# A change to a kernel

A Trainium2 kernel in raw Bass. Each change is traced through the code before it is run; then its result is given, and at the end why.

## The inputs

The reference program's inputs, by name, type and shape:

~~~text
L0_attn_resid_pre: float32 [4, 1024, 256]
L0_attn_W_Q: float32 [16, 256, 128]
L0_attn_W_K: float32 [16, 256, 128]
L0_attn_W_V: float32 [16, 256, 128]
L0_attn_W_O: float32 [16, 128, 256]
L0_attn_b_Q: float32 [16, 128]
L0_attn_b_K: float32 [16, 128]
L0_attn_b_V: float32 [16, 128]
L0_attn_b_O: float32 [256]
L0_ffn_wq_gate: int32 [704, 256]
L0_ffn_s_gate: float32 [704]
L0_ffn_wq_up: int32 [704, 256]
L0_ffn_s_up: float32 [704]
L0_ffn_wq_down: int32 [256, 704]
L0_ffn_s_down: float32 [256]
~~~

## The kernel

This version passes the check below. Parts that the changes do not touch are left out, as marked.

~~~python
from contextlib import ExitStack
import concourse.bass as bass
from concourse import mybir
ALU = mybir.AluOpType
ACT = mybir.ActivationFunctionType
AX_X = mybir.AxisListType.X
F32 = mybir.dt.float32
F32R = mybir.dt.float32r
BF16 = mybir.dt.bfloat16
I32 = mybir.dt.int32
P = 128
BATCH, SEQ, DM = 4, 1024, 256
HEADS, DH = 16, 128
HID = 704
TILES = SEQ // P
KD = DM // P
PAIRS = HEADS // 2
ITER_HEADS = 4
ITERS = HEADS // ITER_HEADS
SLOTS = ITER_HEADS * TILES
HALF = SEQ // 2
HT = -(-HID // P)
HT_AT = [min(P * t, HID - P) for t in range(HT)]
EPS_LN = 1e-5
EPS_ATTN = 1e-6
ZERO_POINT = 128.0
# ... lines 27 to 44 stand in the diff
def tile_chunks(tile):
    blocks = tile % TILES + 1
    at = chunks_until(tile) - CHUNKS[tile % TILES]
    return [(at + c, 4 * c, min(4, blocks - 4 * c)) for c in range(CHUNKS[tile % TILES])]
def pj_at(slot, last):
    if slot < 0 or slot % TILES >= 4 or (last and slot >= SLOTS - TILES):
        return None
    head = slot // TILES + 1
    return 4 * head + slot % TILES, head, slot % TILES
def vp_at(slot, last):
    if slot < 0 or slot % TILES not in (4, 6) or (last and slot >= SLOTS // 2):
        return None
    head = slot // TILES
# ... lines 58 to 66 stand in the diff
        def ps(name, shape, dt=F32):
            return ctx.enter_context(nc.psum_tensor(name, shape, dt))
        def sem(name):
            return ctx.enter_context(nc.semaphore(name))
# ... lines 71 to 74 left out
        wqkv = sb("wqkv", [P, 2, 2, KD, 3, 2 * DH], F32R)
        wo = sb("wo", [P, 2, 2, 2, DM], F32R)
        v_sb = sb("v_sb", [P, 2, 2, TILES, 2 * DH], F32R)
        qk = sb("qk", [P, 2, 2, 2, SEQ], F32R)
        wt = sb("wt", [P, 2, 2, TILES, 2 * P], F32R)
# ... lines 80 to 85 stand in the diff
        bias_sb = sb("bias_sb", [P, 2, BIAS_W])
        bo_sb = sb("bo_sb", [P, DM])
        sdn_sb = sb("sdn_sb", [P, DM])
        sgu_sb = sb("sgu_sb", [P, 2, HT])
# ... lines 90 to 95 left out
        rinv = sb("rinv", [P, 2 * TILES])
        stats = sb("stats", [P, TILES, 6])
        mv = sb("mv", [P, TILES, 2])
        rstd = sb("rstd", [P, 2, TILES])
        xn = e_sb[:, :, :].rearrange("p a n -> p (a n)")[:, 0:TILES * DM].rearrange("p (t d) -> p t d", d=DM)
        v_flat = v_sb[:, :, :, :, :].rearrange("p a b t n -> p a (b t n)")
        qk_flat = qk[:, :, :, :, :].rearrange("p a b c n -> p a (b c n)")
# ... lines 103 to 121 stand in the diff
        ln_aggr = sem("ln_aggr")
        ln_var = sem("ln_var")
        ln_std = sem("ln_std")
        ln_rstd = sem("ln_rstd")
        xn_ready = sem("xn_ready")
# ... lines 127 to 134 stand in the diff
        cos_done = sem("cos_done")
        sin_done = sem("sin_done")
        rot_done = sem("rot_done")
        qk_hi = sem("qk_hi")
        qk_lo = sem("qk_lo")
        vp_ready = sem("vp_ready")
        vraw_ready = sem("vraw_ready")
        v_hi = sem("v_hi")
        v_lo = sem("v_lo")
# ... lines 144 to 147 left out
        negmax_ready = sem("negmax_ready")
        exp_ready = sem("exp_ready")
        w_ready = sem("w_ready")
        sum_done = sem("sum_done")
        tp_ready = sem("tp_ready")
        wt_hi = sem("wt_hi")
        wt_lo = sem("wt_lo")
        z_ready = sem("z_ready")
        z_hi = sem("z_hi")
        z_lo = sem("z_lo")
        den_ready = sem("den_ready")
        rinv_ready = sem("rinv_ready")
# ... lines 160 to 166 stand in the diff
        h_hi = sem("h_hi")
        h_lo = sem("h_lo")
        dn_ready = sem("dn_ready")
# ... lines 170 to 192 stand in the diff
        @block.sync
        def _(sp):
            for dst, src in ((id_sb[:, :], ident), (cos_t[:, :], rope_cos), (sin_t[:, :], rope_sin),
# ... lines 196 to 228 stand in the diff
                r = c % RAW_RING
                for h in range(2):
                    sp.dma_start(swp[64 * h:64 * h + 64, r, :], raw[64 - 64 * h:128 - 64 * h, r, :])\
                        .then_inc(swap_in[r], 16)
            def slot(s, it, g, last):
# ... lines 234 to 266 stand in the diff
                    sp.dma_start(out[bass.ds(b, 1), HALF * c:HALF * (c + 1), :].rearrange("a (t p) d -> p (a t) d", p=P),
# ... lines 268 to 277 stand in the diff
                for n, (a, c) in enumerate(((0, 0), (0, 1), (1, 0))):
                    last = nc.tensor.matmul(dst, stat[a], mov[c], start=start and n == 0, stop=stop and n == 2,
                                            skip_group_check=not check)
                return last
            bank_user = [None]
            def wait_bank():
                if bank_user[0]:
                    pe.wait_ge(*bank_user[0])
# ... lines 286 to 302 left out
            def scores(tile, it):
                head, i = tile // TILES, tile % TILES
# ... lines 305 to 314 left out
            def transposes(tile, it):
                i = tile % TILES
                order = [i] + list(range(i)) if i % 2 else list(range(i + 1))
                pe.wait_ge(w_ready, it * SLOTS + tile + 1)
                for n, first, count in tile_chunks(tile):
                    pe.wait_ge(wt_lo, it * ITER_CHUNKS + n + 1)
                    for j in range(count):
                        k = order[first + j]
                        last = nc.tensor.transpose(tp[:, n % TP_RING, P * j:P * (j + 1)],
                                                   e_sb[:, tile % E_RING, P * k:P * (k + 1)], id_sb[:, :])
                    last.then_inc(tp_ready, 1)
            def weigh_values(pr, it):
                head, p = pr // 4, pr % 4
# ... lines 328 to 334 stand in the diff
                                   [wt[:, pr % 2, q, s, :] for q in range(2)], s == 0, s == 2 * p + 1)
# ... lines 336 to 369 stand in the diff
                    half, k = n // KD, n % KD
                    if k == 0:
                        pe.wait_ge(xn_ready, ln * 2 + half + 1)
                    pe.wait_ge(lt_lo, ln * 4 + n + 1)
# ... lines 374 to 377 left out
            def gate_up(u, b):
                c, h = u // HT, u % HT
                pe.wait_ge(h_ready, b * 2 * HT + u + 1)
# ... lines 381 to 386 left out
            def down(u, b):
                c, h = u // HT, u % HT
                rows = slice(P * h - HT_AT[h], P)
                pe.wait_ge(h_lo, b * 2 * HT + u + 1 + GU_RING)
# ... lines 391 to 397 left out
                if h == HT - 1:
                    last.then_inc(dn_ready, 1)
            pe.wait_ge(const_in, 16 * CONSTS)
# ... lines 401 to 430 stand in the diff
                down(2 * HT - 1, b)
        @block.scalar
# ... lines 433 to 443 stand in the diff
                act.wait_ge(rot_done, n + 1)
                at = 2 * DH + 2 * (head % 2) + c % 2
                nc.scalar.activation(raw[:, c % 2, :], mb[:, :], ACT.Identity,
                                     bias=bias_sb[:, head // 2 % 2, at:at + 1]).then_inc(raw_ready, 1)
            def qk_high(n, c, ring):
                act.wait_ge(rot_done, n + 1 + RAW_RING)
                copy(qk[:, ring, c % 2, 0, HALF * (c // 2):HALF * (c // 2 + 1)], swp[:, c % 2, :]).then_inc(qk_hi, 1)
            def v_high(n, ring, unit):
                act.wait_ge(vraw_ready, n + 1)
                copy(v_sb[:, ring, 0, 2 * unit:2 * unit + 2, :], vraw[:, :, :]).then_inc(v_hi, 1)
            def signs(tile, it):
                keys = P * (tile % TILES + 1)
                act.wait_ge(score_ready, it * SLOTS + tile + 1)
                nc.scalar.activation(sg[:, tile % E_RING, 0:keys], sc[:, tile % 2, 0:keys], ACT.Sign).then_inc(sign_ready, 1)
            def exps(tile, it):
                keys = P * (tile % TILES + 1)
# ... lines 460 to 501 stand in the diff
                    if c < 4:
                        raw_out(b * 64 + c, c, 0)
# ... lines 504 to 518 stand in the diff
                    nc.scalar.activation(raw[:, u % 2, :], sc[:, u % 2, 0:512], ACT.Silu,
                                         scale=sgu_sb[:, 0, u % HT:u % HT + 1]).then_inc(silu_ready, 1)
                silu(0)
                for u in range(2 * HT):
                    if u + 1 < 2 * HT:
                        silu(u + 1)
                    act.wait_ge(h_ready, b * 2 * HT + u + 1 + GU_RING)
                    copy(h_hl[0][:, u % HT, :], swp[:, u % 2, :]).then_inc(h_hi, 1)
        @block.vector
        def _(dve):
            def low(dst, whole, high):
                return nc.vector.tensor_tensor(dst, whole, high.bitcast(F32), ALU.subtract)
# ... lines 531 to 543 stand in the diff
                    nc.vector.bn_stats(stats[:, t, :], src[:, t, :]).then_inc(ln_stat, 1)
                dve.wait_ge(ln_stat, ln * TILES + TILES)
                take_waits(dve)
                for t in range(TILES):
                    nc.vector.bn_aggr(mv[:, t, :], stats[:, t, :]).then_inc(ln_aggr, 1)
                dve.wait_ge(ln_aggr, ln * TILES + TILES)
                nc.vector.tensor_scalar(rstd[:, 0, :], mv[:, :, 1], EPS_LN, None, ALU.add).then_inc(ln_var, 1)
                dve.wait_ge(ln_std, ln + 1)
                nc.vector.reciprocal(rstd[:, 0, :], rstd[:, 1, :]).then_inc(ln_rstd, 1)
                dve.wait_ge(ln_rstd, ln + 1)
# ... lines 554 to 558 left out
                for n in range(2 * KD):
                    half, k = n // KD, n % KD
                    dve.wait_ge(lt_hi, ln * 4 + n + 1)
                    at = slice(HALF * half, HALF * (half + 1))
# ... lines 563 to 568 left out
            def qk_low(n, c, ring):
                dve.wait_ge(qk_hi, n + 1)
                at = slice(HALF * (c // 2), HALF * (c // 2 + 1))
                low(qk[:, ring, c % 2, 1, at], swp[:, c % 2, :], qk[:, ring, c % 2, 0, at]).then_inc(qk_lo, 1)
            def v_bias(n, ring):
                dve.wait_ge(vp_ready, n + 1)
                dve.wait_ge(v_lo, n + 1)
                for j in range(2):
                    last = nc.vector.tensor_tensor(vraw[:, j, :], mb[:, 256 * j:256 * (j + 1)], bias_sb[:, ring, 0:2 * DH], ALU.add)
                last.then_inc(vraw_ready, 1)
            def maxima(tile, it):
                i = tile % TILES
                n, keys, ring = it * SLOTS + tile, P * (i + 1), tile % E_RING
                dve.wait_ge(sign_ready, n + 1)
                diag = sg[:, ring, P * i:keys]
                nc.vector.tensor_tensor(diag, diag, mask_sb[:, :], ALU.mult).then_inc(sign_masked, 1)
                dve.wait_ge(sign_masked, n + 1)
                take_waits(dve)
                nc.vector.tensor_tensor_reduce(e_sb[:, ring, 0:keys], sc[:, tile % 2, 0:keys], sg[:, ring, 0:keys],
                                               SCORE_SCALE, 0.0, ALU.mult, ALU.max, row_max[:, i:i + 1]).then_inc(abs_ready, 1)
                dve.wait_ge(abs_ready, n + 1)
                nc.vector.tensor_scalar(neg_max[:, i:i + 1], row_max[:, i:i + 1], -1.0, None, ALU.mult).then_inc(negmax_ready, 1)
            def sums(tile, it):
                keys = P * (tile % TILES + 1)
                dve.wait_ge(w_ready, it * SLOTS + tile + 1)
                nc.vector.tensor_reduce(row_sum[:, tile % 16:tile % 16 + 1], e_sb[:, tile % E_RING, 0:keys], AX_X, ALU.add,
                                        apply_absolute_value=True).then_inc(sum_done, 1)
            def accumulate(pr, it):
                n, at = it * ITER_PAIRS + pr, 2 * pr % 16
                dve.wait_ge(sum_done, it * SLOTS + 2 * pr + 2)
                nc.vector.tensor_scalar(den[:, at:at + 2], row_sum[:, at:at + 2], EPS_ATTN, None, ALU.add).then_inc(den_ready, 1)
                dve.wait_ge(den_ready, n + 1)
                nc.vector.reciprocal(rinv[:, at:at + 2], den[:, at:at + 2]).then_inc(rinv_ready, 1)
                dve.wait_ge(rinv_ready, n + 1)
                dve.wait_ge(wo_ready, n + 1)
                dve.wait_ge(acc_done, n + 1)
                for j in range(2):
                    row = acc[:, 2 * (pr % 4) + j, :]
# ... lines 607 to 642 stand in the diff
                    last = nc.vector.tensor_tensor(acc[:, t, :], xn[:, t, :], bo_sb[:, :], ALU.add)
# ... lines 644 to 666 stand in the diff
                    nc.vector.scalar_tensor_tensor(swp[:, u % 2, :], sc[:, u % 2, 512:1024], sgu_sb[:, 1, u % HT:u % HT + 1],
                                                   raw[:, u % 2, :], ALU.mult, ALU.mult).then_inc(h_ready, 1)
                def output(c):
                    dve.wait_ge(dn_ready, b * 2 + c + 1)
                    for j in range(2):
                        n = b * 4 + 2 * c + j
                        dve.wait_ge(y_done, n + 1)
                        for k in range(2):
                            last = nc.vector.tensor_tensor(vraw[:, k, :], tp[:, j, 256 * k:256 * (k + 1)], sdn_sb[:, :], ALU.mult)
# ... lines 676 to 682 left out
                for u in range(HT + 2, 2 * HT):
                    hidden(u)
# ... lines 685 to 695 stand in the diff
                nc.gpsimd.tensor_tensor(raw[:, c % 2, :], raw[:, c % 2, :], cos_t[:, HALF * (c // 2):HALF * (c // 2 + 1)],
                                        ALU.mult).then_inc(cos_done, 1)
            def rotate_add(n, c):
                pool.wait_ge(cos_done, n + 1)
                pool.wait_ge(sin_done, n + 1)
                nc.gpsimd.tensor_tensor(swp[:, c % 2, :], swp[:, c % 2, :], raw[:, c % 2, :], ALU.add).then_inc(rot_done, 1)
            def v_low(n, ring, unit):
                pool.wait_ge(v_hi, n + 1)
                at = slice(2 * unit, 2 * unit + 2)
                nc.gpsimd.tensor_tensor(v_sb[:, ring, 1, at, :], vraw[:, :, :], v_sb[:, ring, 0, at, :].bitcast(F32),
                                        ALU.subtract).then_inc(v_lo, 1)
            def weights(tile, it):
                keys = P * (tile % TILES + 1)
                pool.wait_ge(exp_ready, it * SLOTS + tile + 1)
# ... lines 710 to 717 stand in the diff
                    rotate_cos(it * (ITER_PJ // 2) + n // 2 + 1, c)
                    rotate_add(it * ITER_PJ + n, c)
                vp = vp_at(s - 2, last)
# ... lines 721 to 738 stand in the diff
                    nc.gpsimd.tensor_tensor(h_hl[1][:, u % HT, :], swp[:, u % 2, :], h_hl[0][:, u % HT, :].bitcast(F32),
                                            ALU.subtract).then_inc(h_lo, 1)
def kernel(L0_attn_resid_pre, L0_attn_W_Q, L0_attn_W_K, L0_attn_W_V, L0_attn_W_O, L0_attn_b_Q, L0_attn_b_K, L0_attn_b_V,
# ... lines 742 to 753 left out
    w_attn = np.concatenate([qkv.reshape(PAIRS, P, QKV_W), w_o.reshape(PAIRS, P, WO_W)], axis=2)
# ... lines 755 to 763 left out
    w_gu = np.stack([gate, up], axis=1).transpose(2, 0, 1, 3).reshape(P, GU_W)
    hidden = np.concatenate([np.arange(a, a + P) for a in HT_AT])
    w_dn = np.asarray(L0_ffn_wq_down).T[hidden].reshape(HT, P, DM).transpose(1, 0, 2).reshape(P, DN_W)
# ... lines 767 to 780 left out
~~~

## The check

Each version is built for the chip and then run in the instruction-level simulator with its race detector on. The run must end, and the outputs must be finite and agree with the reference within bounds. A version can fail by a data race, a semaphore race, a deadlock, NaN or inf, wrong values, a read of memory that it has not written, or a refusal by the build. The simulator fills memory that was never written with NaN and refuses most reads of bytes that still belong to an earlier tile. The race detector takes semaphore waits and drains, with what follows from them, as order. Queue order serves between TensorE's matmuls and transposes, except in the row-tile case below; on another engine it does not order a compute instruction's write after an earlier compute instruction's read, whatever the distance. It also counts as data races, when nothing orders them, two engines on one PSUM bank and 32-partition quadrant, reads included; two matmuls from different row tiles of one tiling mode into one bank and quadrant; and two Pool instructions in which different Q7 cores both read or both write the same 16 partitions, the cores being counted from each operand's start partition. A wait on an engine's compute instruction covers its earlier compute instructions. Most reads of SBUF or PSUM bytes last written under another tensor's name are refused, padding included.

## Change 1, to the kernel above

~~~diff
--- before.py
+++ after.py
@@ -27,18 +27,23 @@
 SCORE_SCALE = float(DH) ** -0.5
 QKV_W = KD * 3 * 2 * DH
 WO_W = 2 * DM
-PAIR_W = QKV_W + WO_W
+W_CHUNK = WO_W
+W_CHUNKS = (QKV_W + WO_W) // W_CHUNK
 GU_W = KD * 2 * HID
 DN_W = HT * DM
 BIAS_W = 2 * DH + 4
+FIRST_SLOT = 5
 CHUNKS = [-(-(i + 1) // 4) for i in range(TILES)]
 CHUNKS_BEFORE = [sum(CHUNKS[:i]) for i in range(TILES)]
 HEAD_CHUNKS = sum(CHUNKS)
 ITER_CHUNKS = HEAD_CHUNKS * ITER_HEADS
 ITER_PAIRS = SLOTS // 2
 ITER_PJ = 4 * ITER_HEADS
+ITER_WS = 2 * W_CHUNKS
+LAST_SLOT = FIRST_SLOT + SLOTS - 1
 ITER_VP = 2 * ITER_HEADS
 SCORE_RING, TP_RING, Z_RING, RAW_RING, VRAW_RING, GU_RING, ACC_RING, Y_RING = 2, 2, 1, 2, 1, 2, 4, 1
+WS_RING, FW_RING = 2, 4
 E_RING = 4
 def chunks_until(tile):
     return (tile // TILES) * HEAD_CHUNKS + CHUNKS_BEFORE[tile % TILES] + CHUNKS[tile % TILES]
@@ -58,9 +63,6 @@
     pair, unit = head // 2 + 1, 2 * (head % 2) + (slot % TILES - 4) // 2
     return 4 * pair + unit, pair, unit
 def build(nc, x, w_attn, biases, bo, rope_cos, rope_sin, mask, w_gu, w_dn, s_gu, s_dn, ident, out):
-    w_split = nc.dram_tensor("w_split", (PAIRS, P, 2 * PAIR_W), F32, kind="Internal").ap()
-    gu_split = nc.dram_tensor("gu_split", (P, 2 * GU_W), F32, kind="Internal").ap()
-    dn_split = nc.dram_tensor("dn_split", (P, 2 * DN_W), F32, kind="Internal").ap()
     with ExitStack() as ctx:
         def sb(name, shape, dt=F32):
             return ctx.enter_context(nc.sbuf_tensor(name, shape, dt))
@@ -80,6 +82,7 @@
         zt = sb("zt", [P, 2, 2, 2 * P], F32R)
         raw = sb("raw", [P, RAW_RING, HALF])
         swp = sb("swp", [P, RAW_RING, HALF])
+        w_stage = sb("w_stage", [P, WS_RING, W_CHUNK])
         vraw = sb("vraw", [P, 2, 2 * DH])
         e_sb = sb("e_sb", [P, E_RING, SEQ])
         sg = sb("sg", [P, E_RING, SEQ], BF16)
@@ -103,19 +106,23 @@
         gu_hl = [x_[:, 0, 0:GU_W].rearrange("p (k m n) -> p k m n", k=KD, m=2) for x_ in (v_flat, qk_flat)]
         h_hl = [x_[:, 1, 0:HT * HALF].rearrange("p (h n) -> p h n", h=HT) for x_ in (qk_flat, v_flat)]
         dn_hl = [wt[:, 0, q, 1:1 + HT, :] for q in range(2)]
-        stage = [[qk_flat[:, k // 2, (k % 2) * 2048 + 1024 * q:(k % 2) * 2048 + 1024 * (q + 1)] for q in range(2)]
-                 for k in range(4)]
+        fw_stage = [e_sb[:, 2, :], e_sb[:, 3, :], raw[:, :, :].rearrange("p a n -> p (a n)"),
+                    swp[:, :, :].rearrange("p a n -> p (a n)")]
+        fw = [(w_gu[:, HID * j:HID * (j + 1)], [gu_hl[q][:, j // 2, j % 2, :] for q in range(2)]) for j in range(2 * KD)]
+        half_dn = DN_W // 2
+        fw += [(w_dn[:, half_dn * j:half_dn * (j + 1)],
+                [dn_hl[q][:, HT // 2 * j:HT // 2 * (j + 1), :].rearrange("p h n -> p (h n)") for q in range(2)])
+               for j in range(2)]
         sc = ps("sc", [P, SCORE_RING, SEQ])
         tp = ps("tp", [P, TP_RING, 512])
         zp = ps("zp", [P, 512])
         mb = ps("mb", [P, 512])
         const_in = sem("const_in")
         passed = sem("passed")
-        prep_in = [sem(f"prep_in{k}") for k in range(3)]
-        prep_int = sem("prep_int")
-        prep_hi = sem("prep_hi")
-        prep_lo = sem("prep_lo")
-        prep_out = [sem(f"prep_out{k}") for k in range(4)]
+        ws_in = [sem(f"ws_in{k}") for k in range(WS_RING)]
+        ws_hi = sem("ws_hi")
+        ws_lo = sem("ws_lo")
+        bias_in = [sem(f"bias_in{k}") for k in range(2)]
         x_in = sem("x_in")
         acc_init = sem("acc_init")
         ln_stat = sem("ln_stat")
@@ -127,8 +134,6 @@
         lt_ready = sem("lt_ready")
         lt_hi = sem("lt_hi")
         lt_lo = sem("lt_lo")
-        wqkv_in = [sem(f"wqkv_in{k}") for k in range(2)]
-        wo_in = [sem(f"wo_in{k}") for k in range(2)]
         pj_ready = sem("pj_ready")
         raw_ready = sem("raw_ready")
         swap_in = [sem(f"swap_in{k}") for k in range(RAW_RING)]
@@ -160,7 +165,9 @@
         wo_ready = sem("wo_ready")
         acc_done = sem("acc_done")
         zero_done = sem("zero_done")
-        ffw_in = [sem(f"ffw_in{k}") for k in range(3)]
+        fw_in = [sem(f"fw_in{k}") for k in range(FW_RING)]
+        fw_hi = sem("fw_hi")
+        fw_lo = sem("fw_lo")
         gu_ready = sem("gu_ready")
         silu_ready = sem("silu_ready")
         h_ready = sem("h_ready")
@@ -170,23 +177,18 @@
         y_scaled = sem("y_scaled")
         y_done = sem("y_done")
         y_out = sem("y_out")
-        HALF_W = PAIR_W // 2
-        prep = [(w_attn[m, :, j * HALF_W:(j + 1) * HALF_W], HALF_W, False,
-                 [w_split[m, :, q * PAIR_W + j * HALF_W:q * PAIR_W + (j + 1) * HALF_W] for q in range(2)])
-                for m in range(PAIRS) for j in range(2)]
-        prep += [(w_gu[:, j * HID:(j + 1) * HID], HID, True,
-                  [gu_split[:, q * GU_W + j * HID:q * GU_W + (j + 1) * HID] for q in range(2)])
-                 for j in range(2 * KD)]
-        DN_C = DN_W // 2
-        prep += [(w_dn[:, j * DN_C:(j + 1) * DN_C], DN_C, True,
-                  [dn_split[:, q * DN_W + j * DN_C:q * DN_W + (j + 1) * DN_C] for q in range(2)])
-                 for j in range(2)]
-        ints_before = [sum(c[2] for c in prep[:n + 1]) for n in range(len(prep))]
         CONSTS = 7
-        def w_pair(m):
-            row = w_split[m:m + 1, :, :] if isinstance(m, int) else w_split[bass.ds(m, 1), :, :]
-            row = row.rearrange("a p n -> (a p) n").rearrange("p (q n) -> p q n", q=2)
-            return row[:, :, 0:QKV_W], row[:, :, QKV_W:PAIR_W]
+        def w_target(ring, chunk, part):
+            if chunk == W_CHUNKS - 1:
+                return wo[:, ring, part].rearrange("p h n -> p (h n)")
+            return wqkv[:, ring, part].rearrange("p k m n -> p (k m n)")[:, W_CHUNK * chunk:W_CHUNK * (chunk + 1)]
+        def w_split_at(slot):
+            if slot < FIRST_SLOT:
+                return None
+            for chunk, at in enumerate((8, 10, 12, 20)):
+                if slot >= at and (slot - at) % (2 * TILES) == 0:
+                    return (slot - at) // (2 * TILES), chunk
+            return None
         def take_waits(eng):
             eng.sem_inc(passed, 1)
         block = ctx.enter_context(nc.Block())
@@ -196,33 +198,20 @@
                              (bo_sb[:, :], bo),
                              (sdn_sb[:, :], s_dn), (sgu_sb[:, :, :], s_gu), (mask_sb[:, :], mask)):
                 sp.dma_start(dst, src).then_inc(const_in, 16)
-            def prep_store(n):
-                sp.wait_ge(prep_lo, n + 1)
-                for q in range(2):
-                    sp.dma_start(prep[n][3][q], stage[n % 4][q][:, 0:prep[n][1]].bitcast(F32))\
-                        .then_inc(prep_out[n % 4], 16)
-            for n, (src, width, is_int, _) in enumerate(prep):
-                if n >= 3:
-                    sp.wait_ge(prep_lo, n - 2)
-                dst = e_sb[:, n % 3, 0:width]
-                sp.dma_start(dst.bitcast(I32) if is_int else dst, src).then_inc(prep_in[n % 3], 16)
-                if n >= 2:
-                    prep_store(n - 2)
-            prep_store(len(prep) - 2)
-            prep_store(len(prep) - 1)
-            for k in range(4):
-                sp.wait_ge(prep_out[k], 32 * len(range(k, len(prep), 4)))
-            def load_wqkv(m, ring):
-                sp.dma_start(wqkv[:, ring].rearrange("p q k m n -> p q (k m n)").bitcast(F32), w_pair(m)[0])\
-                    .then_inc(wqkv_in[ring], 16)
+            def load_weights(n, m, chunk, ring):
+                at, size = W_CHUNK * chunk, W_CHUNK
+                sp.wait_ge(ws_lo, n + 1)
+                src = w_attn[m:m + 1, :, at:at + size] if isinstance(m, int) else w_attn[bass.ds(m, 1), :, at:at + size]
+                take_waits(sp)
+                sp.dma_start(w_stage[:, ring, :], src.rearrange("a p n -> (a p) n")).then_inc(ws_in[ring], 16)
+            def load_biases(m, ring):
                 src = biases[m:m + 1, :, :] if isinstance(m, int) else biases[bass.ds(m, 1), :, :]
-                sp.dma_start(bias_sb[:, ring, :], src.rearrange("a p n -> (a p) n")).then_inc(wqkv_in[ring], 16)
-            def load_wo(m, ring):
-                sp.dma_start(wo[:, ring].rearrange("p q h n -> p q (h n)").bitcast(F32), w_pair(m)[1])\
-                    .then_inc(wo_in[ring], 16)
+                sp.dma_start(bias_sb[:, ring, :], src.rearrange("a p n -> (a p) n")).then_inc(bias_in[ring], 16)
+            sp.dma_start(xn, x[0, :, :].rearrange("(t p) d -> p t d", p=P)).then_inc(x_in, 16)
             for m in range(2):
-                load_wqkv(m, m)
-                load_wo(m, m)
+                load_biases(m, m)
+                for chunk in range(W_CHUNKS):
+                    load_weights(W_CHUNKS * m + chunk, m, chunk, chunk % WS_RING)
             def swap(n, c):
                 sp.wait_ge(raw_ready, n + 1)
                 sp.wait_ge(qk_lo, n + 1)
@@ -234,33 +223,35 @@
                 pj = pj_at(s - 1, last)
                 if pj:
                     swap(it * ITER_PJ + pj[0], pj[2])
-                if s % (2 * TILES) == 6 and s < SLOTS:
-                    k = s // (2 * TILES)
-                    sp.wait_ge(raw_ready, it * ITER_PJ + 4 * (2 * k + 2))
-                    take_waits(sp)
-                    load_wqkv(k if last else g * 2 + k + 2, k % 2)
-                if s % (2 * TILES) == 1 and s > 1:
-                    k = s // (2 * TILES) - 1
-                    sp.wait_ge(wo_ready, it * ITER_PAIRS + 8 * (k + 1))
-                    take_waits(sp)
-                    load_wo(k if last else g * 2 + k + 2, k % 2)
+                ws = w_split_at(s + 2)
+                if ws and not (last and s + 2 > LAST_SLOT):
+                    k, chunk = ws
+                    m = k if last else g * 2 + k + 2
+                    if chunk == 0:
+                        sp.wait_ge(raw_ready, it * ITER_PJ + 4 * (2 * k + 2))
+                        take_waits(sp)
+                        load_biases(m, k % 2)
+                    load_weights(it * ITER_WS + W_CHUNKS * (k + 2) + chunk, m, chunk, chunk % WS_RING)
             with sp.Fori(0, BATCH) as b:
-                sp.dma_start(xn, x[bass.ds(b, 1), :, :].rearrange("a (t p) d -> p (a t) d", p=P)).then_inc(x_in, 16)
                 for c in range(4):
                     swap(b * 64 + c, c)
-                for s in range(2):
+                for s in range(FIRST_SLOT):
                     slot(s, b * ITERS, None, False)
                 with sp.Fori(0, ITERS - 1) as g:
-                    for s in range(2, SLOTS + 2):
+                    for s in range(FIRST_SLOT, FIRST_SLOT + SLOTS):
                         slot(s, b * ITERS + g, g, False)
-                for s in range(2, SLOTS + 2):
+                for s in range(FIRST_SLOT, LAST_SLOT + 1):
                     slot(s, b * ITERS + ITERS - 1, None, True)
-                sp.wait_ge(wo_ready, b * 64 + 64)
-                for q in range(2):
-                    sp.dma_start(gu_hl[q].rearrange("p k m n -> p (k m n)").bitcast(F32),
-                                 gu_split[:, q * GU_W:(q + 1) * GU_W]).then_inc(ffw_in[q], 16)
-                sp.dma_start(wt[:, 0, :, 1:1 + HT, :].rearrange("p q h n -> p q (h n)").bitcast(F32),
-                             dn_split.rearrange("p (q n) -> p q n", q=2)).then_inc(ffw_in[2], 16)
+                    if s == SLOTS + 1:
+                        sp.wait_ge(tp_ready, b * ITERS * ITER_CHUNKS + ITERS * ITER_CHUNKS)
+                        sp.wait_ge(sum_done, b * ITERS * SLOTS + ITERS * SLOTS)
+                        for n in range(FW_RING):
+                            src = fw[n][0]
+                            sp.dma_start(fw_stage[n][:, 0:src.shape[1]].bitcast(I32), src).then_inc(fw_in[n], 16)
+                for n in range(FW_RING, len(fw)):
+                    src = fw[n][0]
+                    sp.wait_ge(fw_lo, b * len(fw) + n - FW_RING + 1)
+                    sp.dma_start(fw_stage[n % FW_RING][:, 0:src.shape[1]].bitcast(I32), src).then_inc(fw_in[n % FW_RING], 16)
                 for c in range(2):
                     sp.wait_ge(y_done, b * 4 + 2 * c + 2 + Y_RING)
                     take_waits(sp)
@@ -268,10 +259,10 @@
                                  acc[:, 4 * c:4 * c + 4, :]).then_inc(y_out, 16)
                 sp.wait_ge(y_out, b * 32 + 32)
                 take_waits(sp)
+                sp.dma_start(xn, x[bass.ds((b + 1) % BATCH, 1), :, :].rearrange("a (t p) d -> p (a t) d", p=P))\
+                    .then_inc(x_in, 16)
             sp.wait_ge(y_out, 16 * 2 * BATCH)
-            for k in range(2):
-                sp.wait_ge(wqkv_in[k], 32 * (1 + BATCH * ITERS))
-                sp.wait_ge(wo_in[k], 16 * (1 + BATCH * ITERS))
+            sp.wait_ge(x_in, 16 * (BATCH + 1))
         @block.tensor
         def _(pe):
             def product(dst, stat, mov, start=True, stop=True, check=True):
@@ -328,7 +319,7 @@
                 pe.wait_ge(wt_lo, it * ITER_CHUNKS + chunks_until(2 * pr + 1) + TP_RING)
                 if p == 0 and head % 2 == 0:
                     pe.wait_ge(v_lo, it * ITER_VP + 2 * head + 4 + VRAW_RING)
-                pe.wait_ge(z_lo, it * ITER_PAIRS + pr + 1)
+                pe.wait_ge(acc_done, it * ITER_PAIRS + pr + ACC_RING)
                 for s in range(2 * p + 2):
                     key = 2 * p + 1 if s == 0 else s - 1
                     last = product(zp[:, 0:256], [v_sb[:, head // 2 % 2, q, key, DH * (head % 2):DH * (head % 2 + 1)] for q in range(2)],
@@ -336,34 +327,32 @@
                 last.then_inc(z_ready, 1)
             def project_out(pr, it):
                 head = pr // 4
-                pe.wait_ge(z_lo, it * ITER_PAIRS + pr + 1 + Z_RING)
-                wait_bank()
+                pe.wait_ge(z_lo, it * ITER_PAIRS + pr + 1)
                 if pr % 8 == 0:
-                    pe.wait_ge(wo_in[head // 2 % 2], it * 16 + 16)
+                    pe.wait_ge(ws_lo, it * ITER_WS + W_CHUNKS * (head // 2 + 1) + WS_RING)
                 for j in range(2):
-                    last = product(mb[:, 256 * j:256 * (j + 1)], [zt[:, pr % 2, q, P * j:P * (j + 1)] for q in range(2)],
+                    last = product(zp[:, 256 * j:256 * (j + 1)], [zt[:, pr % 2, q, P * j:P * (j + 1)] for q in range(2)],
                                    [wo[:, head // 2 % 2, q, head % 2, :] for q in range(2)])
                 last.then_inc(wo_ready, 1)
-                bank_user[0] = (acc_done, it * ITER_PAIRS + pr + 1 + ACC_RING)
             def slot(s, it, last):
+                if s >= 1 and not (last and s - 1 >= SLOTS):
+                    transposes(s - 1, it)
                 if not (last and s + 2 >= SLOTS):
                     scores(s + 2, it)
-                if s % 2 and s >= 3:
-                    project_out((s - 3) // 2, it)
-                if s % 2 == 0 and s >= 2:
-                    weigh_values((s - 2) // 2, it)
-                if not (last and s >= SLOTS):
-                    transposes(s, it)
+                if s % 2 and s >= 3 and not (last and s - 3 >= SLOTS):
+                    weigh_values((s - 3) // 2, it)
+                if s % 2 == 0 and s >= 4 and not (last and s - 4 >= SLOTS):
+                    project_out((s - 4) // 2, it)
                 pj, vp = pj_at(s, last), vp_at(s, last)
                 if pj:
                     n, head, c = pj
                     if c == 0 and head % 2 == 0:
-                        pe.wait_ge(wqkv_in[head // 2 % 2], it * 32 + 32 * (head // 4 + 1))
+                        pe.wait_ge(ws_lo, it * ITER_WS + W_CHUNKS * (head // 2 + 1) - 1 + WS_RING)
                     project_qk(it * ITER_PJ + n, head // 2 % 2, head % 2, c)
                 if vp:
                     n, pair, unit = vp
                     if unit == 0:
-                        pe.wait_ge(wqkv_in[pair % 2], it * 32 + 32 * (pair // 2 + 1))
+                        pe.wait_ge(ws_lo, it * ITER_WS + W_CHUNKS * (pair + 1) - 1 + WS_RING)
                     project_v(it * ITER_VP + n, pair % 2, unit)
             def norm_transposes(ln):
                 for n in range(2 * KD):
@@ -401,30 +390,29 @@
             with pe.Fori(0, BATCH) as b:
                 norm_transposes(b * 2)
                 pe.wait_ge(lt_lo, b * 8 + 4 + TP_RING)
-                pe.wait_ge(wqkv_in[0], b * 128 + 32)
+                pe.wait_ge(ws_lo, b * (ITERS * ITER_WS) + W_CHUNKS - 1 + WS_RING)
                 bank_user[0] = None
                 for c in range(4):
                     project_qk(b * 64 + c, 0, 0, c)
                     project_v(b * 32 + c, 0, c)
                 for tile in range(2):
                     scores(tile, b * ITERS)
-                for s in range(2):
+                for s in range(FIRST_SLOT):
                     slot(s, b * ITERS, False)
                 with pe.Fori(0, ITERS - 1) as g:
                     it = b * ITERS + g
-                    bank_user[0] = (raw_ready, it * ITER_PJ + pj_at(1, False)[0] + 1)
-                    for s in range(2, SLOTS + 2):
+                    bank_user[0] = (vraw_ready, it * ITER_VP + vp_at(FIRST_SLOT - 1, False)[0] + 1)
+                    for s in range(FIRST_SLOT, FIRST_SLOT + SLOTS):
                         slot(s, it, False)
                 it = b * ITERS + ITERS - 1
-                bank_user[0] = (raw_ready, it * ITER_PJ + pj_at(1, False)[0] + 1)
-                for s in range(2, SLOTS + 2):
+                bank_user[0] = (vraw_ready, it * ITER_VP + vp_at(FIRST_SLOT - 1, False)[0] + 1)
+                for s in range(FIRST_SLOT, LAST_SLOT + 1):
                     slot(s, it, True)
                 norm_transposes(b * 2 + 1)
                 pe.wait_ge(lt_lo, b * 8 + 8 + TP_RING)
-                for q in range(2):
-                    pe.wait_ge(ffw_in[q], b * 16 + 16)
+                pe.wait_ge(fw_lo, b * len(fw) + 2 * KD)
                 gate_up(0, b)
-                pe.wait_ge(ffw_in[2], b * 16 + 16)
+                pe.wait_ge(fw_lo, b * len(fw) + len(fw))
                 for u in range(1, 2 * HT):
                     gate_up(u, b)
                     down(u - 1, b)
@@ -433,11 +421,11 @@
         def _(act):
             def copy(dst, src):
                 return nc.scalar.activation(dst, src, ACT.Copy)
-            for n, (_, width, is_int, _) in enumerate(prep):
-                act.wait_ge(prep_int if is_int else prep_in[n % 3], ints_before[n] if is_int else 16 * (n // 3 + 1))
-                if n >= 4:
-                    act.wait_ge(prep_out[n % 4], 32 * (n // 4))
-                copy(stage[n % 4][0][:, 0:width], e_sb[:, n % 3, 0:width]).then_inc(prep_hi, 1)
+            def weights_high(n, loads, pair_ring, chunk, ring):
+                act.wait_ge(ws_in[ring], loads * 16)
+                copy(w_target(pair_ring, chunk, 0), w_stage[:, ring, :]).then_inc(ws_hi, 1)
+            for n in range(ITER_WS):
+                weights_high(n, n // WS_RING + 1, n // W_CHUNKS, n % W_CHUNKS, n % WS_RING)
             act.wait_ge(const_in, 16 * CONSTS)
             def raw_out(n, c, head):
                 act.wait_ge(pj_ready, n + 1)
@@ -460,42 +448,63 @@
                 act.wait_ge(negmax_ready, it * SLOTS + tile + 1 + SCORE_RING)
                 e = e_sb[:, tile % E_RING, 0:keys]
                 nc.scalar.activation(e, e, ACT.Exp, bias=neg_max[:, tile % TILES:tile % TILES + 1]).then_inc(exp_ready, 1)
+            def z_high(pr, it):
+                act.wait_ge(z_ready, it * ITER_PAIRS + pr + 1)
+                copy(zt[:, pr % 2, 0, :], zp[:, 0:256]).then_inc(z_hi, 1)
+            def wt_high(tile, it):
+                i = tile % TILES
+                for n, first, count in tile_chunks(tile):
+                    at = first + 1 - i % 2
+                    act.wait_ge(tp_ready, it * ITER_CHUNKS + n + 1)
+                    copy(wt[:, tile // 2 % 2, 0, at:at + count, P * (i % 2):P * (i % 2 + 1)],
+                         tp[:, n % TP_RING, 0:P * count].rearrange("p (j n) -> p j n", n=P)).then_inc(wt_hi, 1)
             def slot(s, it, last):
+                if s % 2 == 0 and s >= 4 and not (last and s - 4 >= SLOTS):
+                    z_high((s - 4) // 2, it)
                 pj = pj_at(s - 1, last)
                 if pj:
                     n, head, c = pj
+                    if c == 0 and head % 2 == 0:
+                        act.wait_ge(bias_in[head // 2 % 2], it * 16 + 16 * (head // 4 + 1))
                     raw_out(it * ITER_PJ + n, c, head)
-                if not (last and s + 2 >= SLOTS):
-                    signs(s + 2, it)
-                if not (last and s + 1 >= SLOTS):
-                    exps(s + 1, it)
-                if s % 2 == 0 and s >= 2:
-                    pr = (s - 2) // 2
-                    act.wait_ge(z_ready, it * ITER_PAIRS + pr + 1)
-                    copy(zt[:, pr % 2, 0, :], zp[:, 0:256]).then_inc(z_hi, 1)
                 if not (last and s >= SLOTS):
-                    i = s % TILES
-                    for n, first, count in tile_chunks(s):
-                        at = first + 1 - i % 2
-                        act.wait_ge(tp_ready, it * ITER_CHUNKS + n + 1)
-                        copy(wt[:, s // 2 % 2, 0, at:at + count, P * (i % 2):P * (i % 2 + 1)],
-                             tp[:, n % TP_RING, 0:P * count].rearrange("p (j n) -> p j n", n=P)).then_inc(wt_hi, 1)
+                    exps(s, it)
+                if s >= 1 and not (last and s - 1 >= SLOTS):
+                    wt_high(s - 1, it)
                 pj, vp = pj_at(s - 3, last), vp_at(s - 2, last)
                 if pj:
                     n, head, c = pj
                     qk_high(it * ITER_PJ + n, c, head % 2)
+                if not (last and s + 2 >= SLOTS):
+                    signs(s + 2, it)
                 if vp:
                     n, pair, unit = vp
                     v_high(it * ITER_VP + n, pair % 2, unit)
-            def norm(ln):
+                ws = w_split_at(s)
+                if ws:
+                    k, chunk = ws
+                    if chunk == W_CHUNKS - 1:
+                        act.wait_ge(wo_ready, it * ITER_PAIRS + 8 * (k + 1))
+                    n = W_CHUNKS * (k + 2) + chunk
+                    weights_high(it * ITER_WS + n, it * (ITER_WS // WS_RING) + n // WS_RING + 1, k % 2, chunk, n % WS_RING)
+            def ffn_weights_high(n, b):
+                act.wait_ge(fw_in[n % FW_RING], b * (16 * len(range(n % FW_RING, len(fw), FW_RING))) + 16 * (n // FW_RING + 1))
+                src, dst = fw[n]
+                nc.scalar.activation(dst[0], fw_stage[n % FW_RING][:, 0:src.shape[1]].bitcast(I32), ACT.Copy,
+                                     bias=-ZERO_POINT).then_inc(fw_hi, 1)
+            def norm(ln, b=None):
                 act.wait_ge(ln_var, ln + 1)
                 nc.scalar.activation(rstd[:, 1, :], rstd[:, 0, :], ACT.Sqrt).then_inc(ln_std, 1)
+                if b is not None:
+                    for n in range(FW_RING, len(fw)):
+                        ffn_weights_high(n, b)
                 for n in range(2 * KD):
                     half, k = n // KD, n % KD
                     act.wait_ge(lt_ready, ln * 4 + n + 1)
                     copy(xt[:, 0, k, HALF * half:HALF * (half + 1)], tp[:, n % TP_RING, :]).then_inc(lt_hi, 1)
             with act.Fori(0, BATCH) as b:
                 norm(b * 2)
+                act.wait_ge(bias_in[0], b * 64 + 16)
                 for c in range(6):
                     if c >= 2:
                         qk_high(b * 64 + c - 2, c - 2, 0)
@@ -504,15 +513,16 @@
                         v_high(b * 32 + c, 0, c)
                 for tile in range(2):
                     signs(tile, b * ITERS)
-                exps(0, b * ITERS)
-                for s in range(2):
+                for s in range(FIRST_SLOT):
                     slot(s, b * ITERS, False)
                 with act.Fori(0, ITERS - 1) as g:
-                    for s in range(2, SLOTS + 2):
+                    for s in range(FIRST_SLOT, FIRST_SLOT + SLOTS):
                         slot(s, b * ITERS + g, False)
-                for s in range(2, SLOTS + 2):
+                for s in range(FIRST_SLOT, LAST_SLOT + 1):
                     slot(s, b * ITERS + ITERS - 1, True)
-                norm(b * 2 + 1)
+                for n in range(FW_RING):
+                    ffn_weights_high(n, b)
+                norm(b * 2 + 1, b)
                 def silu(u):
                     act.wait_ge(gu_ready, b * 2 * HT + u + 1)
                     act.wait_ge(h_ready, b * 2 * HT + u + 1)
@@ -531,13 +541,6 @@
             for s, depth in ((negmax_ready, SCORE_RING), (wt_lo, TP_RING), (z_lo, Z_RING), (qk_lo, RAW_RING),
                              (h_ready, GU_RING), (lt_lo, TP_RING), (acc_done, ACC_RING), (y_done, Y_RING)):
                 dve.sem_inc(s, depth)
-            for n, (_, width, is_int, _) in enumerate(prep):
-                if is_int:
-                    dve.wait_ge(prep_in[n % 3], 16 * (n // 3 + 1))
-                    src = e_sb[:, n % 3, 0:width]
-                    nc.vector.tensor_scalar(src, src.bitcast(I32), ZERO_POINT, None, ALU.subtract).then_inc(prep_int, 1)
-                dve.wait_ge(prep_hi, n + 1)
-                low(stage[n % 4][1][:, 0:width], e_sb[:, n % 3, 0:width], stage[n % 4][0][:, 0:width]).then_inc(prep_lo, 1)
             dve.wait_ge(const_in, 16 * CONSTS)
             def norm(ln, src):
                 for t in range(TILES):
@@ -607,36 +610,45 @@
                     last = nc.vector.scalar_tensor_tensor(row, mb[:, 256 * j:256 * (j + 1)], rinv[:, at + j:at + j + 1], row,
                                                           ALU.mult, ALU.add)
                 last.then_inc(acc_done, 1)
+            def z_low(pr, it):
+                dve.wait_ge(z_hi, it * ITER_PAIRS + pr + 1)
+                low(zt[:, pr % 2, 1, :], zp[:, 0:256], zt[:, pr % 2, 0, :]).then_inc(z_lo, 1)
+            def wt_low(tile, it):
+                i = tile % TILES
+                for n, first, count in tile_chunks(tile):
+                    at = first + 1 - i % 2
+                    dve.wait_ge(wt_hi, it * ITER_CHUNKS + n + 1)
+                    hi, lo = [wt[:, tile // 2 % 2, q, at:at + count, P * (i % 2):P * (i % 2 + 1)] for q in range(2)]
+                    low(lo, tp[:, n % TP_RING, 0:P * count].rearrange("p (j n) -> p j n", n=P), hi).then_inc(wt_lo, 1)
             def slot(s, it, last):
-                if not (last and s >= SLOTS):
-                    sums(s, it)
+                if s % 2 == 0 and s >= 4 and not (last and s - 4 >= SLOTS):
+                    z_low((s - 4) // 2, it)
+                if not (last and s + 1 >= SLOTS):
+                    maxima(s + 1, it)
                 vp = vp_at(s - 1, last)
                 if vp:
                     n, pair, unit = vp
+                    if unit == 0:
+                        dve.wait_ge(bias_in[pair % 2], it * 16 + 16 * (pair // 2 + 1))
                     v_bias(it * ITER_VP + n, pair % 2)
-                if not (last and s + 2 >= SLOTS):
-                    maxima(s + 2, it)
-                if s % 2 == 0 and s >= 2:
-                    pr = (s - 2) // 2
-                    dve.wait_ge(z_hi, it * ITER_PAIRS + pr + 1)
-                    low(zt[:, pr % 2, 1, :], zp[:, 0:256], zt[:, pr % 2, 0, :]).then_inc(z_lo, 1)
-                if s % 2 and s >= 3:
-                    accumulate((s - 3) // 2, it)
-                if not (last and s >= SLOTS):
-                    i = s % TILES
-                    for n, first, count in tile_chunks(s):
-                        at = first + 1 - i % 2
-                        dve.wait_ge(wt_hi, it * ITER_CHUNKS + n + 1)
-                        hi, lo = [wt[:, s // 2 % 2, q, at:at + count, P * (i % 2):P * (i % 2 + 1)] for q in range(2)]
-                        low(lo, tp[:, n % TP_RING, 0:P * count].rearrange("p (j n) -> p j n", n=P), hi).then_inc(wt_lo, 1)
+                if s % 2 and s >= 5 and not (last and s - 5 >= SLOTS):
+                    accumulate((s - 5) // 2, it)
                 pj = pj_at(s - 2, last)
                 if pj:
                     n, head, c = pj
                     rotate_sin(it * (ITER_PJ // 2) + n // 2 + 1, c)
+                if s >= 1 and not (last and s - 1 >= SLOTS):
+                    sums(s - 1, it)
+                    wt_low(s - 1, it)
                 pj = pj_at(s - 3, last)
                 if pj:
                     n, head, c = pj
                     qk_low(it * ITER_PJ + n, c, head % 2)
+            def ffn_weights_low(n, b):
+                dve.wait_ge(fw_hi, b * len(fw) + n + 1)
+                src, dst = fw[n]
+                nc.vector.scalar_tensor_tensor(dst[1], fw_stage[n % FW_RING][:, 0:src.shape[1]].bitcast(I32), ZERO_POINT,
+                                               dst[0].bitcast(F32), ALU.subtract, ALU.subtract).then_inc(fw_lo, 1)
             with dve.Fori(0, BATCH) as b:
                 dve.wait_ge(x_in, b * 16 + 16)
                 for t in range(TILES):
@@ -644,23 +656,27 @@
                 last.then_inc(acc_init, 1)
                 norm(b * 2, xn)
                 dve.wait_ge(acc_init, b + 1)
+                dve.wait_ge(bias_in[0], b * 64 + 16)
                 v_bias(b * 32, 0)
                 for c in range(4):
                     if c < 3:
                         v_bias(b * 32 + c + 1, 0)
                     rotate_sin(b * 32 + c // 2 + 1, c)
                     qk_low(b * 64 + c, c, 0)
-                for tile in range(2):
-                    maxima(tile, b * ITERS)
-                for s in range(2):
+                maxima(0, b * ITERS)
+                for s in range(FIRST_SLOT):
                     slot(s, b * ITERS, False)
                 with dve.Fori(0, ITERS - 1) as g:
-                    for s in range(2, SLOTS + 2):
+                    for s in range(FIRST_SLOT, FIRST_SLOT + SLOTS):
                         slot(s, b * ITERS + g, False)
-                for s in range(2, SLOTS + 2):
+                for s in range(FIRST_SLOT, LAST_SLOT + 1):
                     slot(s, b * ITERS + ITERS - 1, True)
                 dve.wait_ge(acc_done, b * 64 + 64 + ACC_RING)
+                for n in range(FW_RING):
+                    ffn_weights_low(n, b)
                 norm(b * 2 + 1, acc)
+                for n in range(FW_RING, len(fw)):
+                    ffn_weights_low(n, b)
                 def hidden(u):
                     dve.wait_ge(silu_ready, b * 2 * HT + u + 1)
                     dve.wait_ge(h_lo, b * 2 * HT + u + 1)
@@ -685,11 +701,17 @@
                 output(1)
         @block.gpsimd
         def _(pool):
-            for s, depth in ((rot_done, RAW_RING), (v_lo, VRAW_RING), (h_lo, GU_RING)):
+            for s, depth in ((rot_done, RAW_RING), (v_lo, VRAW_RING), (h_lo, GU_RING), (ws_lo, WS_RING)):
                 pool.sem_inc(s, depth)
             for r in range(2):
                 for q in range(2):
                     nc.gpsimd.memset(wt[:, r, q, 0, 0:P].bitcast(F32), 0.0).then_inc(zero_done, 1)
+            def weights_low(n, pair_ring, chunk, ring):
+                pool.wait_ge(ws_hi, n + 1)
+                nc.gpsimd.tensor_tensor(w_target(pair_ring, chunk, 1), w_stage[:, ring, :],
+                                        w_target(pair_ring, chunk, 0).bitcast(F32), ALU.subtract).then_inc(ws_lo, 1)
+            for n in range(ITER_WS):
+                weights_low(n, n // W_CHUNKS, n % W_CHUNKS, n % WS_RING)
             pool.wait_ge(const_in, 16 * CONSTS)
             def rotate_cos(swaps, c):
                 pool.wait_ge(swap_in[c % 2], 32 * swaps)
@@ -710,8 +732,8 @@
                 e = e_sb[:, tile % E_RING, 0:keys]
                 nc.gpsimd.tensor_tensor(e, e, sg[:, tile % E_RING, 0:keys], ALU.mult).then_inc(w_ready, 1)
             def slot(s, it, last):
-                if not (last and s + 1 >= SLOTS):
-                    weights(s + 1, it)
+                if not (last and s >= SLOTS):
+                    weights(s, it)
                 pj = pj_at(s - 2, last)
                 if pj:
                     n, head, c = pj
@@ -721,18 +743,22 @@
                 if vp:
                     n, pair, unit = vp
                     v_low(it * ITER_VP + n, pair % 2, unit)
+                ws = w_split_at(s)
+                if ws:
+                    k, chunk = ws
+                    n = W_CHUNKS * (k + 2) + chunk
+                    weights_low(it * ITER_WS + n, k % 2, chunk, n % WS_RING)
             with pool.Fori(0, BATCH) as b:
                 for c in range(4):
                     v_low(b * 32 + c, 0, c)
                     rotate_cos(b * 32 + c // 2 + 1, c)
                     rotate_add(b * 64 + c, c)
-                weights(0, b * ITERS)
-                for s in range(2):
+                for s in range(FIRST_SLOT):
                     slot(s, b * ITERS, False)
                 with pool.Fori(0, ITERS - 1) as g:
-                    for s in range(2, SLOTS + 2):
+                    for s in range(FIRST_SLOT, FIRST_SLOT + SLOTS):
                         slot(s, b * ITERS + g, False)
-                for s in range(2, SLOTS + 2):
+                for s in range(FIRST_SLOT, LAST_SLOT + 1):
                     slot(s, b * ITERS + ITERS - 1, True)
                 for u in range(2 * HT):
                     pool.wait_ge(h_hi, b * 2 * HT + u + 1)
~~~

### Trace

1. The diff, hunk by hunk.
 - Constants: W_CHUNK = 512, W_CHUNKS = (1536 + 512)/512 = 4, ITER_WS = 8, FIRST_SLOT = 5, LAST_SLOT = 36, WS_RING = 2, FW_RING = 4; Z_RING stays 1.
 - Build: the DRAM splits go; w_stage [128, 2, 512] is added; fw_stage aliases e_sb rings 2 and 3, raw and swp.
 - Semaphores: prep_*, wqkv_in, wo_in and ffw_in go; ws_in, ws_hi, ws_lo, bias_in, fw_in, fw_hi and fw_lo come.
 - sync: direct weight, bias and x loads; fw loads.
 - tensor: weigh_values waits on acc_done; project_out moves from mb to zp and changes its z_lo wait; the slot order shifts.
 - scalar, vector, gpsimd: weight splitting inside the slots; z, wt and fw helpers; shifted slots.

2. Chunk schedule. `w_split_at` returns a hit at 8, 10, 12, 20 (k = 0) and 24, 26, 28, 36 (k = 1). The loop runs s = 5..36, so each iteration has exactly 8 chunks. sync issues at s + 2, so its hits fall at s = 6, 8, 10, 18, 22, 24, 26, 34. The first five slots give none. Counts agree across sync, ACT and Pool.

3. Could a load overwrite w_stage too early? `sp.wait_ge(ws_lo, n + 1)` with Pool's initial increment of 2 means n - 1 lows are done, that is chunks 0..n-2. Chunk n uses ring n % 2, whose last user is n - 2, and its low follows its high. For it = 0, k = 0, chunk 0: n = 8 and ACT waits `ws_in[0]` for 16 * (0 + 4 + 1) = 80, the fifth load on that ring. Only one load per ring semaphore is in flight, as the Trainium skill asks on its DMA page for a semaphore counted in 16s. Closed.

4. Does PE read weights before their split? Head 2 at slot 8 waits ws_lo 4*2 - 1 + 2 = 9, so 7 lows, which covers n = 4, 5, 6 (pair 1). Head 4 at slot 24 waits 13, so 11 lows, covering n = 8, 9, 10. Batch 1 starts at 32 + 5 = 37, so 35 lows, covering n = 32, 33, 34, which iteration 3 splits with m = 0. These hold.

5. Is a weight ring overwritten while it is in use? Chunk 0 of k = 0 is loaded after raw_ready reaches it*16 + 8, so head 1's projection is complete. Chunk 3 at s = 20 waits wo_ready it*16 + 8, so pairs 0..7, the readers of wo ring 0, are done. Biases sit behind the same raw_ready wait, and older v_bias reads are ordered through the mb bank chain, whose loop entry value is vraw_ready it*8 + 4 + 1 for project_v n = 4 at slot 4. Slot 36 gives n = 12 = 8 + 4, so the chain continues correctly.

6. Feed-forward staging. At s = 33 sync waits for all tp_ready and all sum_done. Tile 31 is transposed and summed at slot 32, so e_sb rings 2 and 3 have no reader left. raw and swp are last used near slot 22, and DVE's qk_low there precedes the final sum_done. Destinations in v_sb, qk and wt are written after ACT's z_high(15), which waited on z_ready of pair 15, so PE has finished with them. Widths are 704 and 768, both within 1024. Closed.

7. x reload: xn lies in e_sb rings 0 and 1. The reload follows `sp.wait_ge(y_out, b * 32 + 32)`, after the batch. x_in counts 16 per load, and the final wait is 80 = 16 * 5. Closed.

8. The z path. zp is one 2 KiB bank, now written by weigh_values (columns 0..255) and by project_out (columns 0..511). The users in order are: weigh_values(pr) at PE s = 2pr + 3; z_high(pr) on ACT and z_low(pr) on DVE at s = 2pr + 4, both reading zp; project_out(pr) at PE s = 2pr + 4, reading zt and writing zp; accumulate(pr) on DVE at s = 2pr + 5.
 weigh_values waits acc_done it*16 + pr + 4. With the initial 4, accumulations 0..pr-1 are done, so it is safe to overwrite zp.

9. Does project_out wait for its own z_low? The new line is `pe.wait_ge(z_lo, it * ITER_PAIRS + pr + 1)`. The vector block still preloads: `(z_lo, Z_RING)` is an unchanged line in the sem_inc loop, with Z_RING = 1. For it = 0, pr = 0 the wait is z_lo ≥ 1, met by the preload alone. For pr = 3 it is 4, so one preload plus three lows, pairs 0..2. For the last pair of it = 0, pr = 15, it is 16, so lows 0..14. In every trip the low of the same pair is missing. The removed line had `+ 1 + Z_RING`, which covered the pair itself.

10. Does another PE wait cover it? In slot 4, before project_out(0), PE runs transposes(3) and scores(6). transposes(3) waits w_ready 4, given by Pool's weights(3), which needs ACT's exps(3) in ACT slot 3, before z_high(0) in ACT slot 4. Its wt_lo wait is n + 1 with depth 2: tile 3 has one chunk, n = 3, so two lows, tiles 0 and 1, done by DVE slot 2. The scores lines are left out. By the depth SCORE_RING = 2, a ring wait on tile 4 would be met by maxima(4), which DVE runs in slot 3. z_low(0) opens DVE slot 4, after all of these. Nothing printed orders z_high(0) or z_low(0) before project_out(0).
 For a later pair, say pr = 3 at s = 10, transposes(9) and scores(12) lean on ACT slot 9 and DVE slot 9 at the latest, again before z_high(3) in slot 10. A two-chunk tile does not help, since its second chunk needs only lows up to the previous tile's last.

11. Consequence. project_out(0) can read zt while ACT writes the high part and DVE the low part. It also writes zp, on all partitions of that bank, while ACT and DVE still read zp. The Trainium skill's PSUM page says TensorE writing a bank and quadrant at the same time as ScalarE or VectorE reads it is a collision that the hardware does not arbitrate. On the first two pairs zt may also still be unwritten.

12. Space: w_stage adds 4 KiB per partition. The total cannot be formed, since some allocations are left out.

13. Operands: w_stage is fp32 in SBUF for ACT and Pool, and Pool's subtract touches no PSUM. The int32 staging tile goes into ACT Copy with an immediate bias and into a DVE scalar_tensor_tensor with an immediate scalar, all starting at partition 0. Nothing printed refuses them.

14. Weighing: the chunk schedule, feed-forward staging and x reload hold. The z_lo wait is one short on every trip, counted with the preload. That leaves unordered accesses to zt and to the zp bank, first at pair 0 of the first batch. Uninitialised reads or wrong values would be later symptoms of the same gap. The forecast is a data race.

Verdict before the run: it fails with a data race (chance of passing: 4 in 100).

### Result

The version failed with a data race.

~~~text
RaceCondition: Single-core race (core 0)
READ(zt) without proper synchronization with prior op WRITE(zt) which is Activation instruction #43, but this READ is only synchronized with Activation instructions through #39.
Prior Instruction I-3692 : ACT Activation wait:S[z_ready]>=R[Activation_tmp_3689] out=[dt.float32r@zt_set:[[1024, 128], [1, 256]]] in=[dt.float32@zp_set:[[512, 128], [1, 256]], 0, 1, 0] func=ActivationFunctionType.Copy  update:S[z_hi]++1
Current Instruction I-806 :  PE Matmult wait:S[ws_lo]>=R[PE_tmp_803] out=[dt.float32@zp_set:[[512, 128], [1, 256]]] in=[dt.float32r@wo_set:[[2048, 128], [1, 256]], dt.float32r@zt_set:[[1024, 128], [1, 128]]] start_tensor_calc=True stop_tensor_calc=False tile_size=(128, 128) tile_position=(0, 0) 
~~~

## Trying a fix

Steps 9 and 10 found it: PE I-806, `project_out`, reads `zt` ordered only through Activation #39, before #43, I-3692 (`z_high`). The wait must count `Z_RING`. Step 8 missed a companion slip: `accumulate` still reads `mb`, although the product now lands in `zp`; both need mending.

~~~diff
--- before.py
+++ after.py
@@ -328,5 +328,5 @@
             def project_out(pr, it):
                 head = pr // 4
-                pe.wait_ge(z_lo, it * ITER_PAIRS + pr + 1)
+                pe.wait_ge(z_lo, it * ITER_PAIRS + pr + 1 + Z_RING)
                 if pr % 8 == 0:
                     pe.wait_ge(ws_lo, it * ITER_WS + W_CHUNKS * (head // 2 + 1) + WS_RING)
@@ -608,5 +608,5 @@
                 for j in range(2):
                     row = acc[:, 2 * (pr % 4) + j, :]
-                    last = nc.vector.scalar_tensor_tensor(row, mb[:, 256 * j:256 * (j + 1)], rinv[:, at + j:at + j + 1], row,
+                    last = nc.vector.scalar_tensor_tensor(row, zp[:, 256 * j:256 * (j + 1)], rinv[:, at + j:at + j + 1], row,
                                                           ALU.mult, ALU.add)
                 last.then_inc(acc_done, 1)
~~~

The wait now includes `z_low(pr)`, which follows `z_high(pr)`, so both halves of `zt` are written and `zp` is released. `accumulate` then reads the projected product, and `acc_done` guards that bank before the next `weigh_values`. No cycle appears: `weigh_values(pr)` runs one PE slot earlier and needs only earlier accumulations. The remaining risk is a fault in the staging or the left-out lines that the first race hid; passing is likelier than not. Chance of passing: 83 in 100.

The patched version passed the check.

The run confirms that the patched version passes the simulator check; it was not run on a chip. The patch cures the fault: the wait counts the pair's own low again, as before the change, and `accumulate` reads the bank that receives the projection. It gives up no part of the change. Dropping the preload of `z_lo` with its `Z_RING` entry would be another place to mend the wait, provided that no left-out line counts on it. Neither hunk was tested alone.

## Why change 1 failed

The deciding rule is the code's semaphore count: a wait on a preloaded semaphore must add the preload to the number of lows it needs. Before the change, `+ 1 + Z_RING` did so, and with it `project_out` had the pair's own low, which itself follows the pair's high.

The second fault has its own rule: a consumer has to read the tensor that its producer now writes. `wo_ready` orders `accumulate` after `project_out`, but no wait moves the product from `zp` to `mb`.

A chip would be harmed: the matmul can read `zt` before it is written, and its write to the `zp` bank can meet reads by ACT and DVE, which the Trainium skill's PSUM page calls a collision that the hardware does not arbitrate.

The trace in hindsight. Step 9 decided it, and the failing run bears it out.

Step 8 is false where it lists `accumulate(pr)` among the users of `zp`: in the failing version its source is `mb[:, 256 * j:256 * (j + 1)]`. Step 14 is too narrow in "Uninitialised reads or wrong values would be later symptoms of the same gap", since `accumulate` would read a bank without the output projection even with the `z_lo` wait right (not run). The patched version has `zp` there.

Step 10 rested partly on left-out `scores` lines. The message settles that doubt: PE's order on ACT stops before the write of `zt`. A read of unwritten `zt`, in step 11, was not seen in a run.

To carry over. When a wait's ring-depth term is dropped, check that the semaphore's preload goes too, or that the lower count is all that the wait needs. When a product moves to another PSUM tensor, check that its consumer reads the new one.
